# A change to a kernel

A Trainium2 kernel in Tile for eight cores. Each change is traced through the code before it is run; then its result is given, and at the end why.

## The reference

~~~python
import numpy as np
import jax
import jax.numpy as jnp
def _softmax(x, axis=-1):
    return jax.nn.softmax(x, axis=axis)
def _gelu(x):
    return jax.nn.gelu(x, approximate=True)
def _silu(x):
    return jax.nn.silu(x)
def _sigmoid(x):
    return jax.nn.sigmoid(x)
def _layernorm(x, axis=-1, eps=1e-05):
    m = jnp.mean(x, axis=axis, keepdims=True)
    v = jnp.var(x, axis=axis, keepdims=True)
    return (x - m) / jnp.sqrt(v + eps)
def _scatter_add(tgt, idx, src, axis=0):
    return tgt.at[idx].add(src)
def _segment_sum(src, seg, n):
    return jax.ops.segment_sum(src, seg, n)
kernel_name = 'mk_rec_standalone_d1_rec_r8_61f274'
def setup_float32(seed: int=0):
    np.random.seed(seed)
    _w = jnp.asarray
    def _rec_inputs():
        import jax
        import jax.numpy as jnp
        _rk = jax.random.key(0)
        r_x_emb = -0.000849101 + 1.0004 * jax.random.normal(jax.random.fold_in(_rk, 1), (512, 39, 16), jnp.float32)
        return r_x_emb
    r_x_emb = _rec_inputs()
    def _L0_rec_setup():
        import jax, jax.numpy as jnp
        import numpy as np
        NUM_FIELD = 39
        CIN_SIZE = [128, 128]
        EMBED_DIM = 16
        BATCH = 256
        key = jax.random.key(0)
        k1, k2, k3 = jax.random.split(key, 3)
        x_emb = jax.random.normal(k1, (BATCH, NUM_FIELD, EMBED_DIM), dtype=jnp.float32)
        W0 = jax.random.normal(k2, (CIN_SIZE[0], NUM_FIELD * NUM_FIELD), dtype=jnp.float32) * 0.02
        W1 = jax.random.normal(k3, (CIN_SIZE[1], CIN_SIZE[0] * NUM_FIELD), dtype=jnp.float32) * 0.02
        return {'x_emb': x_emb, 'W0': W0, 'W1': W1}
    _L0_rec_all = _L0_rec_setup()
    _L0_rec_in = {k: v for k, v in _L0_rec_all.items() if k in ('W0', 'W1')}
    del _L0_rec_all
    return {'r_x_emb': r_x_emb, 'L0_rec_W0': _L0_rec_in['W0'], 'L0_rec_W1': _L0_rec_in['W1']}
def reference_float32(r_x_emb, L0_rec_W0, L0_rec_W1):
    import jax
    import jax.numpy as jnp
    def _L0_rec_ref(x_emb, W0, W1):
        import jax, jax.numpy as jnp
        import numpy as np
        NUM_FIELD = 39
        CIN_SIZE = [128, 128]
        EMBED_DIM = 16
        BATCH = 256
        B, F, D = x_emb.shape
        x = x_emb
        outs = []
        for W in (W0, W1):
            last = x.shape[1]
            inter = (x[:, :, None, :] * x_emb[:, None, :, :]).reshape(B, last * F, D)
            x = jnp.einsum('bid,hi->bhd', inter, W)
            outs.append(x.sum(axis=-1))
        return jnp.concatenate(outs, axis=-1)
    y = _L0_rec_ref(r_x_emb, L0_rec_W0, L0_rec_W1)
    return y
_drawn_inputs = setup_float32
def setup_float32(seed=0):
    import zlib
    import numpy as np
    out = dict(_drawn_inputs(seed))
    spreads = {}
    factors = {}
    for name, (base, spread) in spreads.items():
        noise = np.random.default_rng([zlib.crc32(name.encode()), seed]).standard_normal(out[name].shape)
        drawn = base * np.exp(spread * noise) if base else spread * noise
        out[name] = jnp.asarray(drawn.astype(out[name].dtype))
    for name, factor in factors.items():
        out[name] = (out[name] * factor).astype(out[name].dtype)
    return out
def setup_inputs():
    return {k: jnp.asarray(v).astype(jnp.bfloat16) for k, v in setup_float32(0).items()}
def reference(**inputs):
    out = reference_float32(**{k: v.astype(jnp.float32) for k, v in inputs.items()})
    return jax.tree.map(lambda v: v.astype(jnp.bfloat16), out)
~~~

## The kernel

This version passes the check below.

~~~python
import ml_dtypes
import numpy as np
import concourse.bass as bass
from concourse import mybir
M8 = ("core_a", "core_b", "hbm")
F, D, H, BL = 39, 16, 128, 64
NT = 7
def input_shard_spec():
    return {"r_x_emb": (M8, None, None), "L0_rec_W1": (M8, None)}
T_SQ = (1, 2, 3, 4)
CC, CW = 272, 65
def _const_table():
    p = np.arange(128)
    mask = [
        np.repeat(((p[:, None] // D) % n == np.arange(n)[None, :]).astype(np.float32), 40, axis=1) for n in (4, 2)
    ]
    mask.append((p[:, None] % 32 == np.arange(32)[None, :]).astype(np.float32))
    corr = np.zeros((128, len(T_SQ), CW), np.float32)
    for k, t in enumerate(T_SQ):
        for r in range(117):
            i, sh = r % F, 3 * t + r // F
            corr[r, k, i] -= 0.5
            corr[r, k, (i + sh) % F] -= 0.5
    return np.concatenate(mask + [corr.reshape(128, -1)], axis=1).astype(ml_dtypes.bfloat16)
def kernel(tc, ins, outs):
    nc = tc.nc
    bf, f32 = mybir.dt.bfloat16, mybir.dt.float32
    mult, add = mybir.AluOpType.mult, mybir.AluOpType.add
    ACTF = mybir.ActivationFunctionType
    ET = mybir.EngineType
    x, w0, w1 = ins["r_x_emb"], ins["L0_rec_W0"], ins["L0_rec_W1"]
    out = outs[0]
    tab_np = _const_table()
    NCT = tab_np.shape[1]
    table = nc.inline_tensor(tab_np, name="ctable")
    with (
        tc.sbuf_pool(name="sb", bufs=1) as sb,
        tc.psum_pool(name="pacc", bufs=2) as pacc,
        tc.psum_pool(name="pb", bufs=5) as pb,
        tc.psum_pool(name="pm", bufs=1) as pm,
    ):
        xT = sb.tile([117, 512], bf, name="xT")
        A = [sb.tile([128, 512], bf, name=f"A{h}") for h in range(2)]
        Bd = {t: sb.tile([117, 512], bf, name=f"Bd{t}") for t in (5, 6)}
        selF = sb.tile([117, 3 * F], bf, name="selF")
        ct = sb.tile([128, NCT], bf, name="ct")
        w0f = sb.tile([128, 58 * F], bf, name="w0f")
        w0T = sb.tile([117, NT, H], bf, name="w0T")
        w1s = sb.tile([128, 16 * F], bf, name="w1s")
        w1a = sb.tile([128, 8, 16 * F], bf, name="w1a")
        P = sb.tile([117, NT, BL * D], bf, name="P")
        xg = sb.tile([128, 8, 40], bf, name="xg")
        Xb2 = sb.tile([128, 4, 2, 40], bf, name="Xb2")
        Xb4 = sb.tile([128, 4, 4, 40], bf, name="Xb4")
        x1T = sb.tile([128, 8, H], bf, name="x1T")
        Gs = sb.tile([128, 40, BL], bf, name="Gs")
        opart = [sb.tile([128, H], bf, name=f"opart{k}") for k in range(2)]
        ob = [sb.tile([32, 2 * H], bf, name=f"ob{k}") for k in range(2)]
        oall = [sb.tile([32, 8, 2 * H], bf, name=f"oall{k}") for k in range(2)]
        warm = sb.tile([128, 512], bf, name="warm")
        cyc = sb.tile([128, 58], bf, name="cyc")
        selB = sb.tile([128, 20, F], bf, name="selB")
        selS = sb.tile([128, 12, F], bf, name="selS")
        selA = sb.tile([117, 4, F], bf, name="selA")
        idt = sb.tile([128, 128], bf, name="idt")
        we2 = sb.tile([128, 19, 37], bf, name="we2")
        Dw = sb.tile([128, 20, F], bf, name="Dw")
        ident = idt[:]
        def free_ap(base, dims):
            return bass.AP(base.tensor, base.offset, [list(base.ap[0])] + dims)
        def sel(lo, hi, t):
            if t in T_SQ:
                return selS[lo:hi, 3 * t - 3 : 3 * t, :].rearrange("p r i -> p (r i)")
            n = 2 if t == 6 else 3
            return selB[lo:hi, 3 * t : 3 * t + n, :].rearrange("p r i -> p (r i)")
        ROWS = {0: (0, 64), 1: (64, 117), None: (0, 117)}
        xv = x[:, :, :].rearrange("b i d -> i b d")
        nc.sync.dma_start(out=xT[78:117, :].rearrange("i (b d) -> i b d", d=D), in_=xv[:, 0:32, :])
        nc.sync.dma_start(out=w0f[:, 0 : F * F], in_=w0[:, :])
        for r in range(3):
            nc.sync.dma_start(
                out=A[1][r * F : r * F + F, :].rearrange("i (b d) -> i b d", d=D), in_=xv[:, 32:64, :]
            )
        nc.sync.dma_start(out=ct[:], in_=table[:, :])
        nc.sync.dma_start(
            out=w1s[:].rearrange("i (h j) -> i h j", j=F),
            in_=w1[:, :].rearrange("h (i j) -> i h j", j=F),
        )
        for r in range(2):
            nc.sync.dma_start(out=Bd[6][r * F : r * F + F, :], in_=A[1][18 + r : 18 + r + F, :])
        with tc.manual_schedule(engines={ET.PE, ET.Activation, ET.DVE, ET.Pool}):
            nc.gpsimd.memset(cyc[:], 0.0)
            for lo, hi, k in ((0, F, 0), (0, F, -39), (64, 117, 14), (64, 117, -25)):
                nc.gpsimd.affine_select(
                    out=cyc[lo:hi, :], in_=cyc[lo:hi, :], compare_op=mybir.AluOpType.not_equal, fill=1.0,
                    base=k, pattern=[[1, 58]], channel_multiplier=-1,
                )
            nc.gpsimd.memset(cyc[64:78, :], 0.0)
            nc.gpsimd.memset(idt[:], 0.0)
            nc.gpsimd.affine_select(
                out=idt[:], in_=idt[:], compare_op=mybir.AluOpType.not_equal, fill=1.0,
                base=0, pattern=[[1, 128]], channel_multiplier=-1,
            )
            nc.vector.memset(warm[:], 0.0)
            nc.vector.memset(xT[0:78, :], 0.0)
            nc.vector.memset(xg[:, :, F : F + 1], 1.0)
            nc.vector.tensor_copy(selA[:], free_ap(cyc[0:117, :], [[0, 4], [1, F]]))
            nc.vector.tensor_tensor(
                selS[:], free_ap(cyc[:, 3:], [[1, 12], [1, F]]), free_ap(cyc[:, :], [[0, 12], [1, F]]), op=add
            )
            nc.vector.tensor_copy(selB[:], free_ap(cyc[:, :], [[1, 20], [1, F]]))
            nc.vector.memset(selF[0:64, :], 0.0)
            nc.vector.tensor_copy(selF[64:117, :], selS[64:117, 9:12, :].rearrange("p r i -> p (r i)"))
            with tc.collective(
                replica_groups=[list(range(8))], shared_outs=[w1a[:], oall[0][:], oall[1][:]], sems=3
            ) as cc:
                s_w1, s_o0, s_o1 = cc.sems
                pw = pm.tile([128, 512], f32, name="pw", tag="m")
                def dummy(n, cols=128):
                    for _ in range(n):
                        nc.tensor.matmul(pw[:, 0:cols], warm[:, 0:128], warm[:, 0:cols], start=True, stop=True)
                def mk_B(t, h, rt):
                    m = 78 if t == 6 else 117
                    ps = pb.tile([128, 512], f32, name="psB", tag="b")
                    lo, hi = ROWS[rt]
                    src = A[h] if rt is not None else xT
                    nc.tensor.matmul(ps[0:m, :], sel(lo, hi, t), src[lo:hi, :], start=True, stop=True)
                    return ps
                def prod(ps, t, h):
                    m = 78 if t == 6 else 117
                    dst = P[0:m, t, h * 512 : h * 512 + 512]
                    if t in T_SQ:
                        nc.scalar.activation(dst, ps[0:m, :], ACTF.Square, scale=0.5**0.5)
                    else:
                        nc.vector.tensor_tensor(dst, ps[0:m, :], A[h][0:m, :], op=mult)
                def mk_x1(t, h, acc, first=False, last=False, gs=range(4)):
                    m = 78 if t == 6 else 117
                    n = 4 // len(acc)
                    for g in gs:
                        nc.tensor.matmul(
                            acc[g // n][:, (g % n) * H : (g % n) * H + H],
                            P[0:m, t, h * 512 + g * 128 : h * 512 + g * 128 + 128],
                            w0T[0:m, t, :],
                            start=(first and g % n == 0),
                            stop=last,
                            skip_group_check=True,
                        )
                def mk_xg():
                    ps = pm.tile([128, 512], f32, name="psx", tag="m")
                    for g in range(8):
                        nc.tensor.matmul(
                            ps[:, g * F : g * F + F], A[g // 4][0:F, (g % 4) * 128 : (g % 4) * 128 + 128],
                            idt[0:F, 0:F], start=True, stop=True,
                        )
                    nc.scalar.copy(xg[:, :, 0:F], ps[:, 0 : 8 * F].rearrange("p (g j) -> p g j", j=F))
                def mk_Xbd(h):
                    src = xg[:, 4 * h : 4 * h + 4, :]
                    dst, c0, n = (Xb2, 160, 2) if h == 0 else (Xb4, 0, 4)
                    nc.gpsimd.tensor_tensor(
                        dst[:],
                        free_ap(src, [[40, 4], [0, n], [1, 40]]),
                        free_ap(ct[:, c0:], [[0, 4], [40, n], [1, 40]]),
                        op=mult,
                    )
                def mk_G(gs, Xb, n, pools=(pb,) * 4):
                    nr, w = 8 // n, 16 * n
                    pss = [
                        pl.tile([128, 512], f32, name="psG", tag="b" if pl is pb else "m") for pl in pools[:nr]
                    ]
                    for k, g in enumerate(gs):
                        for rt in range(nr):
                            rows = slice(w * rt, w * rt + w)
                            nc.tensor.matmul(
                                pss[rt][:, k * 40 * n : (k + 1) * 40 * n],
                                x1T[rows, g, :],
                                Xb[rows, g % 4, :, :].rearrange("p b j -> p (b j)"),
                                start=True,
                                stop=True,
                            )
                    return pss
                def ev_G(pss, gs, n):
                    nr, ng = len(pss), len(gs)
                    for rt in range(nr):
                        src = pss[rt][:, 0 : ng * n * 40].rearrange("p (g b j) -> p g b j", g=ng, j=40)
                        dst = (
                            Gs[:, :, 8 * gs[0] : 8 * gs[0] + 8 * ng]
                            .rearrange("p j (g r b) -> p g r b j", g=ng, r=nr)[:, :, rt, :, :]
                        )
                        if rt % 2 == 0:
                            nc.scalar.copy(dst, src)
                        else:
                            nc.vector.tensor_copy(dst, src)
                dummy(5, 512)
                psA = [pacc.tile([128, 512], f32, name="psA", tag="acc") for _ in range(2)]
                selA128 = selA[:].rearrange("p r i -> p (r i)")[:, 0:128]
                for q in range(2):
                    nc.tensor.matmul(
                        psA[q][:, 0:256], selA128, xT[:, q * 256 : q * 256 + 256], start=True, stop=True
                    )
                nc.scalar.copy(A[0][:, 0:256], psA[0][:, 0:256])
                nc.vector.tensor_copy(A[0][:, 256:512], psA[1][:, 0:256])
                b1 = mk_B(1, 0, None)
                b2 = mk_B(2, 0, None)
                w0v = w0f[:, 0 : F * F].rearrange("p (a b) -> p a b", a=F)
                nc.gpsimd.tensor_copy(we2[:, :, 0:18], w0v[:, 20:39, 21:39])
                nc.gpsimd.tensor_copy(Dw[:, 0, :], w0f[:, 0 : F * F : F + 1])
                prod(b1, 1, 0)
                prod(b2, 2, 0)
                nc.vector.tensor_copy(we2[:, :, 18:37], w0v[:, 20:39, 0:19])
                nc.vector.tensor_copy(
                    w0f[:, F * F :].rearrange("p (a b) -> p a b", a=19)[:, :, 20:39], w0v[:, 0:19, 20:39]
                )
                nc.vector.tensor_tensor(
                    Dw[:, 1:20, 0:20],
                    free_ap(w0f[:, 1:], [[1, 19], [40, 20]]),
                    free_ap(w0f[:, F:], [[F, 19], [40, 20]]),
                    op=add,
                )
                b0 = mk_B(0, 0, 0)
                b3 = mk_B(3, 0, 1)
                prod(b3, 3, 0)
                b5 = mk_B(5, 0, 0)
                b4 = mk_B(4, 0, 1)
                prod(b4, 4, 0)
                nc.vector.tensor_tensor(
                    Dw[:, 1:20, 20:39],
                    free_ap(we2[:, :, :].rearrange("p a b -> p (a b)"), [[1, 19], [38, 19]]),
                    free_ap(w0f[:, 800 + F :], [[F, 19], [40, 19]]),
                    op=add,
                )
                prod(b0, 0, 0)
                prod(b5, 5, 0)
                pw0 = [pacc.tile([117, 4, H], f32, name="pw0", tag="acc") for _ in range(2)]
                Dwf = Dw[:].rearrange("p s i -> p (s i)")
                for k, t in enumerate((1, 2, 3, 4, 5, 6, 0)):
                    m = 78 if t == 6 else 117
                    nc.tensor.matmul(
                        pw0[k // 4][0:m, k % 4, :], Dwf[:, 117 * t : 117 * t + m], ident,
                        start=(k % 4 == 0), stop=(t != 0), skip_group_check=True,
                    )
                b6 = mk_B(6, 0, 0)
                nc.scalar.copy(w0T[:, 1:5, :], pw0[0][:])
                nc.scalar.copy(w0T[:, 5, :], pw0[1][:, 0, :])
                nc.scalar.copy(w0T[0:78, 6, :], pw0[1][0:78, 1, :])
                mk_xg()
                for r in range(3):
                    nc.gpsimd.dma_start(out=Bd[5][r * F : r * F + F, :], in_=A[1][15 + r : 15 + r + F, :])
                prod(b6, 6, 0)
                b0 = mk_B(0, 1, 0)
                b1 = mk_B(1, 1, 1)
                prod(b0, 0, 1)
                prod(b1, 1, 1)
                b2 = mk_B(2, 1, 0)
                b3 = mk_B(3, 1, 1)
                prod(b2, 2, 1)
                mk_Xbd(0)
                cc.remote_dma_broadcast_einops(w1a[:], w1s[:], remote_sem=s_w1, repeat="R p f -> S p R f")
                cc.wait_inc(s_w1, 16, acquire=[w1a[:]])
                mk_Xbd(1)
                acc0 = [pacc.tile([128, 512], f32, name="acc0", tag="acc")]
                mk_x1(1, 0, acc0, first=True)
                mk_x1(2, 0, acc0)
                for k, t in enumerate(T_SQ):
                    nc.tensor.matmul(
                        pw0[1][0:CW, 2, :], ct[0:117, CC + CW * k : CC + CW * k + CW], w0T[:, t, :],
                        start=False, stop=(t == T_SQ[-1]), skip_group_check=True,
                    )
                nc.scalar.copy(w0T[:, 0, :], pw0[1][:, 2, :])
                prod(b3, 3, 1)
                bF = pb.tile([128, 512], f32, name="psB", tag="b")
                nc.tensor.matmul(bF[0:117, :], selF[:], A[1][0:117, :], start=True, stop=True)
                prod(Bd[6], 6, 1)
                prod(bF, 4, 1)
                prod(Bd[5], 5, 1)
                for t in (3, 4, 5, 6):
                    mk_x1(t, 0, acc0)
                mk_x1(0, 0, acc0, last=True)
                nc.scalar.copy(x1T[:, 0:4, :], acc0[0][:].rearrange("p (g h) -> p g h", g=4))
                acc1 = [
                    pacc.tile([128, 512], f32, name="acc1", tag="acc"),
                    pm.tile([128, 512], f32, name="acc2", tag="m"),
                    pacc.tile([128, 512], f32, name="acc3", tag="acc"),
                ]
                def x1_group(g):
                    for k, t in enumerate((1, 0, 2, 6, 3, 4, 5)):
                        mk_x1(t, 1, acc1, first=(k == 0), last=(k == 6), gs=(g,))
                    eng = nc.scalar.copy if g % 2 else nc.vector.tensor_copy
                    eng(x1T[:, 4 + g, :], acc1[g][:, 0:H])
                x1_group(0)
                x1_group(1)
                x1_group(2)
                acc1.append(pacc.tile([128, 512], f32, name="acc4", tag="acc"))
                gh0 = mk_G((0, 1, 2, 3), Xb2, 2)
                ev_G(gh0, (0, 1, 2, 3), 2)
                g45 = mk_G((4, 5), Xb4, 4, (pm, pb))
                x1_group(3)
                ev_G(g45, (4, 5), 4)
                ev_G(mk_G((6,), Xb4, 4), (6,), 4)
                ev_G(mk_G((7,), Xb4, 4), (7,), 4)
                wv = w1a[:].rearrange("i r (h j) -> i r h j", j=F)
                po = [
                    pacc.tile([128, 512], f32, name="po0", tag="acc"),
                    pm.tile([128, 512], f32, name="po1", tag="m"),
                ]
                pf = [pb.tile([128, 512], f32, name="pf", tag="b") for _ in range(2)]
                def mk_out(h, j):
                    c = j % 4
                    lhs = Gs[:, j, 32 * h : 32 * h + 32]
                    if j == F:
                        nc.tensor.matmul(pf[h][0:32, H : 2 * H], lhs, ident, start=True, stop=True,
                                         tile_position=(0, 0), skip_group_check=True)
                        return
                    nc.tensor.matmul(
                        po[h][32 * c : 32 * c + 32, 0:H].rearrange("p (r h) -> p r h", r=8),
                        lhs, wv[:, :, :, j], start=(j < 4), stop=(j >= F - 4),
                        tile_position=(0, 32 * c),
                    )
                def fold(h):
                    nc.tensor.matmul(pf[h][0:32, 0:H], ct[:, 240:272], opart[h][:], start=False, stop=True,
                                     tile_position=(0, 0), skip_group_check=True)
                def send(h, sem):
                    cc.remote_dma_broadcast_einops(oall[h][:], ob[h][:], remote_sem=sem, repeat="R p f -> S p R f")
                for h in range(2):
                    for j in [F] + list(range(F)):
                        mk_out(h, j)
                    nc.scalar.copy(opart[h][:], po[h][:, 0:H])
                    nc.vector.tensor_copy(ob[h][:, 0:H], pf[h][0:32, H : 2 * H])
                fold(0)
                nc.vector.tensor_copy(ob[0][:, H : 2 * H], pf[0][0:32, 0:H])
                send(0, s_o0)
                fold(1)
                nc.scalar.copy(ob[1][:, H : 2 * H], pf[1][0:32, 0:H])
                send(1, s_o1)
                cc.wait_inc(s_o0, 16, acquire=[oall[0][:]])
                cc.wait_inc(s_o1, 16, acquire=[oall[1][:]])
        ov = out[:, :].rearrange("(r k b) f -> k b r f", r=8, k=2)
        for k in range(2):
            nc.sync.dma_start(out=ov[k], in_=oall[k][:])
~~~

## The check

Each version is built for the chip and then run in the instruction-level simulator with its race detector on. The run must end, and the outputs must be finite and agree with the reference within bounds. A version can fail by a data race, a semaphore race, a deadlock, NaN or inf, wrong values, a read of memory that it has not written, or a refusal by the build. The simulator fills memory that was never written with NaN and refuses most reads of bytes that still belong to an earlier tile. Tile gives a tile its slot at its first write; tiles of one tag take their slots in the order in which the code first writes them, while other ready work may be reordered; a deadlock over slots is found when the kernel is built. The race detector takes semaphore waits and drains, with what follows from them, as order. Queue order serves between TensorE's matmuls and transposes, except in the row-tile case below; on another engine it does not order a compute instruction's write after an earlier compute instruction's read, whatever the distance. It also counts as data races, when nothing orders them, two engines on one PSUM bank and 32-partition quadrant, reads included; two matmuls from different row tiles of one tiling mode into one bank and quadrant; and two Pool instructions in which different Q7 cores both read or both write the same 16 partitions, the cores being counted from each operand's start partition. A wait on an engine's compute instruction covers its earlier compute instructions. Most reads of SBUF or PSUM bytes last written under another tensor's name are refused, padding included.

## Change 1, to the kernel above

~~~diff
--- before.py
+++ after.py
@@ -2,6 +2,7 @@
 import numpy as np
 import concourse.bass as bass
 from concourse import mybir
+from concourse.libnrt import PhysicalAddress, get_dma_mask_from_physical, logical_to_physical_core_id
 M8 = ("core_a", "core_b", "hbm")
 F, D, H, BL = 39, 16, 128, 64
 NT = 7
@@ -55,7 +56,6 @@
         x1T = sb.tile([128, 8, H], bf, name="x1T")
         Gs = sb.tile([128, 40, BL], bf, name="Gs")
         opart = [sb.tile([128, H], bf, name=f"opart{k}") for k in range(2)]
-        ob = [sb.tile([32, 2 * H], bf, name=f"ob{k}") for k in range(2)]
         oall = [sb.tile([32, 8, 2 * H], bf, name=f"oall{k}") for k in range(2)]
         warm = sb.tile([128, 512], bf, name="warm")
         cyc = sb.tile([128, 58], bf, name="cyc")
@@ -298,6 +298,7 @@
                 ev_G(mk_G((6,), Xb4, 4), (6,), 4)
                 ev_G(mk_G((7,), Xb4, 4), (7,), 4)
                 wv = w1a[:].rearrange("i r (h j) -> i r h j", j=F)
+                ob = [oall[h][:, 0, :] for h in range(2)]
                 po = [
                     pacc.tile([128, 512], f32, name="po0", tag="acc"),
                     pm.tile([128, 512], f32, name="po1", tag="m"),
@@ -318,8 +319,6 @@
                 def fold(h):
                     nc.tensor.matmul(pf[h][0:32, 0:H], ct[:, 240:272], opart[h][:], start=False, stop=True,
                                      tile_position=(0, 0), skip_group_check=True)
-                def send(h, sem):
-                    cc.remote_dma_broadcast_einops(oall[h][:], ob[h][:], remote_sem=sem, repeat="R p f -> S p R f")
                 for h in range(2):
                     for j in [F] + list(range(F)):
                         mk_out(h, j)
@@ -327,12 +326,29 @@
                     nc.vector.tensor_copy(ob[h][:, 0:H], pf[h][0:32, H : 2 * H])
                 fold(0)
                 nc.vector.tensor_copy(ob[0][:, H : 2 * H], pf[0][0:32, 0:H])
-                send(0, s_o0)
                 fold(1)
                 nc.scalar.copy(ob[1][:, H : 2 * H], pf[1][0:32, 0:H])
-                send(1, s_o1)
-                cc.wait_inc(s_o0, 16, acquire=[oall[0][:]])
-                cc.wait_inc(s_o1, 16, acquire=[oall[1][:]])
+                for arm in tc.SwitchCoreId([ET.Pool]):
+                    base = arm.logical - arm.logical % 8
+                    node = arm.logical // 128 if False else arm.node_id_4
+                    def place(r):
+                        phys = logical_to_physical_core_id((base + r) % 128, node)
+                        return phys, PhysicalAddress.from_phys(phys, node_id=node)
+                    def mask(r):
+                        return get_dma_mask_from_physical(place(r)[0], place(0)[0])
+                    r = arm.logical % 8
+                    dst = place(0)[1]
+                    for h, sem in ((0, s_o0), (1, s_o1)):
+                        if r:
+                            cc.remote_dma(
+                                oall[h][:, r, :], ob[h][:], remote_sem=sem,
+                                pid=dst.pnc, routing_id=dst.rid, dma_engine_mask=mask(r),
+                            )
+                    if r == 0:
+                        for h, sem in ((0, s_o0), (1, s_o1)):
+                            cc.wait_inc(
+                                sem, sum(mask(q).bit_count() for q in range(1, 8)), acquire=[oall[h][:]]
+                            )
         ov = out[:, :].rearrange("(r k b) f -> k b r f", r=8, k=2)
         for k in range(2):
             nc.sync.dma_start(out=ov[k], in_=oall[k][:])
~~~

### Trace

1. The hunks, in the diff's order.
 - Hunk 1 imports `PhysicalAddress`, `get_dma_mask_from_physical` and `logical_to_physical_core_id`.
 - Hunk 2 drops the two `ob` tiles, [32, 256] bf16 each.
 - Hunk 3 rebinds `ob[h]` to `oall[h][:, 0, :]`, a [32, 256] view of partitions 0-31, the first 512 of 4096 bytes per partition.
 - Hunk 4 removes `send`, which broadcast `ob[h]` into `oall[h]` on all eight cores.
 - Hunk 5 removes both sends and both unconditional waits for 16 on `s_o0` and `s_o1`. It adds a per-core switch on the Pool engine: ranks 1 to 7 send to rank 0, and rank 0 alone waits.
 - The PSUM tiles, their tags and the weight exchange on `s_w1` are untouched.

2. Is there space? Two tiles of 512 bytes per partition go away and nothing is allocated. SBUF use shrinks, so no sum is needed.

3. Are the new operands legal? `nc.vector.tensor_copy(ob[h][:, 0:H], pf[h][0:32, H : 2 * H])` now writes `oall[h][0:32, 0, 0:128]` from PSUM partitions 0-31. The output is bf16 in SBUF with unit step, and there is one PSUM input. The ScalarE copy into `ob[1][:, H : 2 * H]` has the same form. Dim 0 still steps one row per partition and column 0 of the middle dim is a plain byte offset, so each access stays inside its tensor.

4. Does the alias of `ob` and `oall` make a write conflict on rank 0? Locally rank 0 writes slot 0 only, in bytes 0-511. The incoming writes go to `oall[h][:, r, :]` with r = 1..7: rank 1 fills bytes 512-1023, rank 4 fills 2048-2559, rank 7 fills 3584-4095. These ranges are disjoint from each other and from slot 0, and `if r:` keeps rank 0 from sending to itself.

5. Does a sender read its slot before it is complete? For h = 0 the slot is filled by VectorE after the h = 0 outputs and again after `fold(0)`. For h = 1 VectorE fills the first half and ScalarE the second. The send names `ob[h][:]`, all 256 columns, so Tile sees both writers as dependencies of the Pool-issued transfer. The later output DMA also reads slot 0 on the sender, and two reads do not conflict.

6. The semaphore amounts. Rank 0 waits once per semaphore for `sum(mask(q).bit_count() for q in range(1, 8))`, while each sender passes `dma_engine_mask=mask(r)`. Both expressions call the same function with the same pair of cores, so the seven terms match the seven masks. The old constant 16 was the total of the old eight-way broadcast, self included, so the new sum need not equal it. Whether a remote send adds exactly one per mask bit is decided inside `cc.remote_dma`, which is not printed. The Trainium skill's account of ordinary transfers, in which participating engines add one each and the sequencer or the remaining engines fill up to 16, does not settle it. No fault is charged here.

7. Can different increments satisfy the wait early? Each of `s_o0` and `s_o1` has one wait on rank 0, and its value is the total of all senders of that half. No earlier wait on the same semaphore exists, and no partial count is used. If the increments are as masked, the wait passes only when all seven slots have landed.

8. The core numbering. For logical core 11, `base` is 8, r is 3, the destination is core 8, and the send goes to slot 3. For core 0, base is 0 and r is 0. For core 7, base is 0 and r is 7. The expression `arm.logical // 128 if False else arm.node_id_4` always yields `arm.node_id_4`. The destination is consistent within the group of eight.

9. Which waits left with the removed block? Previously every core executed `cc.wait_inc(s_o0, 16, acquire=[oall[0][:]])` and the same for `s_o1`, after every core had received eight slots. Now those acquires stand under `if r == 0:`. Ranks 1 to 7 neither receive nor wait.

10. Who writes `oall[h]` on rank 3? The local copies write slot 0. The send `oall[h][:, r, :]` lands at `pid=dst.pnc`, which is rank 0's memory, so it does not fill rank 3's own slot 3. No other core sends to rank 3, because `dst = place(0)[1]` in every arm. No memset of `oall` exists anywhere. Slots 1 to 7 on rank 3, bytes 512-4095 on 32 partitions in both tiles, are therefore never written.

11. Are those bytes read on rank 3? After the collective, `nc.sync.dma_start(out=ov[k], in_=oall[k][:])` stands outside the switch and runs on every core. It reads all eight slots. The rearrangement `"(r k b) f -> k b r f"` puts slots 1 to 7 into output rows 64 to 511, so seven eighths of the output on ranks 1 to 7 come from unwritten bytes. Slot 0 would also hold rank 3's own rows where rank 0's belong.

12. Does a line close this? The input spec shards the inputs only; no printed line restricts the output to rank 0 or guards the final DMA. A checker that looked solely at rank 0's result would see correct rows, but the run covers every core, and the read on ranks 1 to 7 happens regardless of whose output is compared.

13. Ranking. The read of slots 1 to 7 by the output DMA on seven of eight cores is certain on every schedule. The semaphore amount in step 6 is only an open question. The memory holds the NaN fill. The forecast is a read of memory never written, met at the final output DMA; the remaining chance of a pass rests on only rank 0 being examined.

Verdict before the run: it reads memory that it has not written, or goes out of bounds (chance of passing: 30 in 100).

### Result

The version read memory that it had not written, or went out of bounds.

~~~text
concourse.bass_interp.WorkerFailure: Worker process crashed during simulation: 2 (exit code 1), 3 (exit code 1), 4 (exit code 1), 5 (exit code 1), 6 (exit code 1), 7 (exit code 1), 8 (exit code 1)
Worker 2 raised RuntimeError: Attempt to read data for sbuf tensor oall0_125 (id: 25) accessed memory that's partially uninitialized
(The other workers' errors are in this exception's `raised`, and on stderr.)
~~~

## Trying a fix

Steps 10 and 11 found this. Workers 2 to 8 correspond to ranks 1 to 7, and `oall0_125` is `oall[0]`, read by the first output DMA with slots 1 to 7 unwritten. The repair confines that read to rank 0, the only core that gathers.

~~~diff
--- before.py
+++ after.py
@@ -346,9 +346,8 @@
                             )
                     if r == 0:
+                        ov = out[:, :].rearrange("(r k b) f -> k b r f", r=8, k=2)
                         for h, sem in ((0, s_o0), (1, s_o1)):
                             cc.wait_inc(
                                 sem, sum(mask(q).bit_count() for q in range(1, 8)), acquire=[oall[h][:]]
                             )
-        ov = out[:, :].rearrange("(r k b) f -> k b r f", r=8, k=2)
-        for k in range(2):
-            nc.sync.dma_start(out=ov[k], in_=oall[k][:])
+                            nc.gpsimd.dma_start(out=ov[h], in_=oall[h][:])
~~~

Only rank 0 now reads all eight slots, inside the arm that announces their counts, so each output DMA waits for its half. The DMA moves to the Pool queue because the switch covers Pool alone. Two risks remain: the check may compare the output of ranks 1 to 7, which they no longer write, and a remote send may not add one per mask bit. They leave a pass somewhat more likely than not. Chance of passing: 57 in 100.

The patched version passed the check.

The run confirms that the check accepts a gather whose output only rank 0 writes, so it does not need `out` from ranks 1 to 7, and that the masked counts hold in the simulator; the patched version was not run on a chip. The patch cures the unwritten read and keeps the gather. It gives up output on seven cores and moves both output DMAs from the sync queue to Pool. The worker-to-rank match is likely, not printed.

## Why change 1 failed

The rule is the check's: a DMA's read of SBUF bytes never written fails. In the first kernel the same DMA was safe because each core received all eight slots, and the `acquire=` of its `cc.wait_inc` calls made the later reads of `oall` wait for them.

On a chip ranks 1 to 7 of the failing version would copy stale SBUF bytes to `out`; whether those copies are ever used is not printed.

The trace in hindsight. The forecast was right, and steps 10 and 11 decided it. Step 9 is false in "every core executed `cc.wait_inc(s_o0, 16, acquire=[oall[0][:]])`": by default it executes nothing and only declares a count, for which later accesses of `oall` wait. Step 1's "rank 0 alone waits" and step 9's "Ranks 1 to 7 neither receive nor wait" are wrong about the waiting too: the output DMA after the switch waits on every core for the largest count that any arm announced, and the join pads ranks 1 to 7 up to it, so there the wait passes without any slot having arrived. The amounts left open in step 6 rested on `cc.remote_dma`, which is not printed; the patched version keeps those lines, so the simulator accepts them. The doubt left in step 13 is settled as step 12 had said: the read fails on the other cores whatever is compared.

To carry over. When a broadcast to every core becomes a gather to one, check on each other core that every later read of the receive buffer is either guarded or still has a writer for every slot that it reads.
